# A change to a kernel

A Trainium2 kernel in raw Bass. Each change is traced through the code before it is run; then its result is given, and at the end why.

## The inputs

From the reference program:

~~~python
kernel_name = 'mk_lm_tower_d1_tok_ids512_r4_286baa'
~~~

The reference program's inputs, by name, type and shape:

~~~text
x: int32 [16, 1024]
L0_tok_emb_table: float32 [3750, 128]
L0_tok_W_e2h: float32 [128, 128]
L0_tok_b_e2h: float32 [128]
L0_tok_conv_w: float32 [6, 256, 128, 3]
L0_tok_conv_b: float32 [6, 256]
L0_tok_W_h2e: float32 [128, 128]
L0_tok_b_h2e: float32 [128]
L0_attn_Wq1: float32 [128, 128]
L0_attn_Wk1: float32 [128, 128]
L0_attn_Wq2: float32 [128, 128]
L0_attn_Wk2: float32 [128, 128]
L0_attn_Wv: float32 [128, 128]
L0_attn_Wo: float32 [128, 128]
L0_attn_gw1: float32 [8, 32]
L0_attn_gb1: float32 [32]
L0_attn_gw2: float32 [32, 16]
L0_attn_gb2: float32 [16]
L0_attn_gw3: float32 [16, 1]
L0_attn_gb3: float32 [1]
L0_ffn_ln_g: float32 [128]
L0_ffn_ln_b: float32 [128]
L0_ffn_attn_w: float32 [128, 128]
L0_ffn_attn_b: float32 [128]
L0_ffn_gate_w: float32 [8, 128]
L0_ffn_fc1_w: float32 [8, 512, 128]
L0_ffn_fc1_b: float32 [8, 512]
L0_ffn_fc2_w: float32 [8, 128, 512]
L0_ffn_fc2_b: float32 [8, 128]
L0_ffn_next_w: float32 [128, 128]
L0_ffn_next_b: float32 [128]
~~~

## The kernel

This version passes the check below. Parts that the changes do not touch are left out, as marked.

~~~python
from contextlib import ExitStack
import numpy as np
import concourse.bass as bass
from concourse import mybir
F32 = mybir.dt.float32
BF16 = mybir.dt.bfloat16
I32 = mybir.dt.int32
ALU = mybir.AluOpType
ACT = mybir.ActivationFunctionType
AX = mybir.AxisListType.X
P = 128
L = 1024
T = L // P
H = 8
HD = P // H
VW = HD + 1
U = 2 * H
STEPS = U * T
E = 8
FC = 4
WS = 4
NW = P // WS
LAYERS, TAPS = 6, 3
RING = 4
NPART = 6
KSC = NPART * HD
KST = KSC + 3
Q_PART = (0, 0, 0, 1, 1, 2)
K_PART = (0, 1, 2, 0, 1, 0)
LAG_T = T + 4
LAG_V = LAG_T + 2
CH = 256
NC = L // CH
RES = 0.7071067811865476
EPS = 1e-5
QC = L // 4
def two(kind):
    return [(kind, 0), (kind, 1)]
CONV = [("conv" + half, l, c) for l in range(LAYERS) for c in range(NC) for half in "ag"]
QK = [[("qk", a, w, k) for w in range(2) for k in range(2)] for a in range(2)]
PRE = [("gather",)] + two("embT") + two("e2h") + CONV + two("h2e") + [("ln1",)] + two("xnT") + QK[0] + two("v")
POST = ([("snap",), ("std",), ("win",), ("hid1",), ("hid2",), ("logit",), ("alpha",)] + two("attT") + two("wo")
        + [("ln2",), ("ln3",)] + two("nT") + [("attw", c) for c in range(NC)]
        + [("fc1", c, j) for c in range(NC) for j in range(2)] + [("gelu1",)]
        + [("fc2", c) for c in range(NC)] + two("next") + [("gelu2",)])
ENGINES = {
    "msplit": ("pool",), "mrow": ("pe", "act"), "unit": ("pe", "dve", "pool"), "vcopy": ("pool",), "hcopy": ("pool",), "snap": ("pool", "act"),
    "std": ("act",),
    "win": ("pe", "dve"), "hid1": ("pe", "dve"), "hid2": ("pe", "dve"), "logit": ("pe", "act", "pool"),
    "alpha": ("pe", "dve", "pool"), "attT": ("pe", "act"), "wo": ("pe", "dve"), "ln2": ("dve", "pool"),
    "ln3": ("dve", "pool"), "nT": ("pe", "act"), "attw": ("pe", "act"), "fc1": ("pe", "act"), "gelu1": ("act",),
    "fc2": ("pe", "act"), "next": ("pe", "dve"), "gelu2": ("act", "pool"), "gather": (), "embT": ("pe", "act"),
    "e2h": ("pe", "act"), "conva": ("pe", "act"), "convg": ("pe", "act", "pool"), "h2e": ("pe", "dve"),
    "ln1": ("dve", "pool"), "xnT": ("pe", "act"), "qk": ("pe", "act", "pool"), "v": ("pe", "dve"),
}
READER = {k: ("dve" if "dve" in v else "act") for k, v in ENGINES.items() if "pe" in v}
COST = {"mrow": 1, "unit": 4, "win": 5, "hid1": 9, "hid2": 9, "logit": 8, "alpha": 3, "attT": 4, "wo": 9, "nT": 4,
        "attw": 7, "fc1": 9, "fc2": 18, "next": 9, "embT": 4, "e2h": 9, "conva": 13, "convg": 13, "h2e": 9, "xnT": 4,
        "qk": 9, "v": 9}
GAP = {("std",): 2, ("win",): 2, ("hid1",): 2, ("hid2",): 2, ("logit",): 2, ("alpha",): 2, ("attT", 0): 3,
       ("wo", 0): 2, ("ln3",): 5, ("nT", 0): 6, ("attw", 0): 2, ("gelu1",): 1, ("fc2", 0): 4, ("next", 0): 2,
       ("embT", 0): 1, ("e2h", 0): 2, ("conva", 0, 0): 2, ("h2e", 1): 3, ("ln1",): 2, ("xnT", 0): 5,
       **{task: 2 for task in QK[0]}}
SLOTS = {"ln1": (2, 3, 4), "ln2": (0, 1, 2, 3, 4), "ln3": (0, 1, 2, 3), "alpha": (0, 1, 2, 3, 4),
         "gelu2": (0, 1, 2, 3, 4), "snap": (0, 1)}
def plan():
    at = {n: [] for n in range(STEPS)}
    for j in range(U):
        at[j * T].append(("mrow", j))
        at[j * T + LAG_V % T + 1].append(("unit", j))
    for n, task in {1: QK[1][0], 3: QK[1][1], 4: ("vcopy", 0), 5: QK[1][2], 9: QK[1][3], 10: ("gather",),
                    14: ("vcopy", 1)}.items():
        at[n].append(task)
    post, pre = [list(POST), T + LAG_V % T + 2], [list(PRE[1:]), T + 6]
    cost = lambda tasks: sum(COST.get(t[0], 0) for t in tasks)
    share = cost(BODY_TASKS) / (STEPS - 2 * T)
    for n in range(STEPS):
        for stage in (post, pre):
            tasks, first = stage
            while tasks and first <= n and n % T in SLOTS.get(tasks[0][0], range(T)):
                task = tasks[0]
                done = cost([t for m in range(n) for t in at[m]])
                on_pe = task[0] in COST
                if stage is pre and on_pe and at[n] and cost(at[n]) + COST[task[0]] > 18:
                    break
                if stage is pre and on_pe and done + cost(at[n]) + COST[task[0]] / 2 > share * (n + 1):
                    break
                at[n].append(tasks.pop(0))
                if task == ("wo", 1):
                    at[n].append(("hcopy",))
                first = n + (GAP.get(tasks[0], 1) if tasks else 0)
            stage[1] = first
    assert not post[0] and not pre[0], (post, pre)
    for j in range(1, U + 1):
        at[j * T - 2].append(("msplit", j))
    return at
BODY_TASKS = [("mrow", j) for j in range(U)] + [("unit", j) for j in range(U)] + QK[1] + POST + PRE
STEP = plan()
BODY = [task for n in range(STEPS) for task in STEP[n]]
TAIL = [("mrow", 0), ("unit", 0), ("unit", 1)] + POST
PHASES = {"pre": PRE, "body": BODY, "tail": TAIL}
class Side:
    def __init__(self, sems):
        self.sems = sems
    def upto(self, phase, i, eng, task):
        tasks = PHASES[phase]
        n = 0 if task is None else tasks.index(task) + 1
        count = sum(eng in ENGINES[t[0]] for t in tasks[:n])
        if phase == "pre":
            return count
        count += sum(eng in ENGINES[t[0]] for t in PRE)
        return i * sum(eng in ENGINES[t[0]] for t in BODY) + count
def tower_kernel(nc, ids, table, consts, w_e2h, b_e2h, conv_w, conv_b, w_h2e, b_h2e, wq1, wk1, wq2, wk2, wv, wo,
                 gw1, gb1, gw2, gb2, gw3, gb3, ln_g, ln_b, attn_w, attn_b, fc1_w, fc1_b, fc2_w, fc2_b,
                 next_w, next_b, out):
    NB = ids.shape[0] - 1
    with ExitStack() as ctx:
        def sb(name, shape, dt=F32):
            return ctx.enter_context(nc.sbuf_tensor(name, shape, dt))
        def sem(name):
            return ctx.enter_context(nc.semaphore(name))
        ps_s = ctx.enter_context(nc.psum_tensor("ps_s", [P, 2, L], F32))
        ps_t = ctx.enter_context(nc.psum_tensor("ps_t", [P, 2, 512], F32))
        ps_o = ctx.enter_context(nc.psum_tensor("ps_o", [P, 512], F32))
        ps_w = ctx.enter_context(nc.psum_tensor("ps_w", [P, 512], F32))
        cst = sb("cst", [P, P + NW + P])
        ident = cst[:, 0:P]
        win_mean = cst[:, P:P + NW]
        win_rep = cst[0:NW, P + NW:P + NW + P]
        ident_b = sb("ident_b", [P, P], BF16)
        cw = sb("cw", [P, LAYERS, TAPS, 2 * P])
        cb = sb("cb", [P, 2 * LAYERS])
        cb_half = sb("cb_half", [P, 2 * LAYERS])
        we2h, wh2e = sb("we2h", [P, P]), sb("wh2e", [P, P])
        wqk = sb("wqk", [P, 2, 2, P])
        wv_s, wo_s, wattn, wnext = sb("wv_s", [P, P]), sb("wo_s", [P, P]), sb("wattn", [P, P]), sb("wnext", [P, P])
        col = sb("col", [P, 2])
        row = sb("row", [P, 4, P])
        g1 = sb("g1", [H * 8, 2, P])
        g2 = sb("g2", [P, 4 * HD])
        g3 = sb("g3", [4 * HD, 4])
        g1b, g2b = sb("g1b", [P, 1]), sb("g2b", [4 * HD, 1])
        g3b, g3h = sb("g3b", [NW, 1]), sb("g3h", [NW, 1])
        rs_pow = sb("rs_pow", [P, T])
        part = sb("part", [P, 2, 2, 3, L], BF16)
        qst = sb("qst", [KST, RING, L], BF16)
        kst = sb("kst", [KST, RING, L], BF16)
        exps = sb("exps", [P, RING, L])
        junk = sb("junk", [P, 2, L], BF16)
        negmax, rowmin, sumsq = (sb(n, [P, RING, T]) for n in ("negmax", "rowmin", "sumsq"))
        mparts = sb("mparts", [P, 3, T], BF16)
        mrest = sb("mrest", [P, 2, T])
        mrow = sb("mrow", [3 * T, P], BF16)
        v_next, v_cur = sb("v_next", [P, T, H * VW]), sb("v_cur", [P, T, H * VW + 32 - VW])
        o_t = sb("o_t", [P, QC])
        o_all = sb("o_all", [P, U, T, HD])
        recip, mean_all, sq_all, dif_all = (sb(n, [P, U, T]) for n in ("recip", "mean_all", "sq_all", "dif_all"))
        gin = sb("gin", [P, T, H, 8])
        gtmp = sb("gtmp", [P, 4, U * T])
        winm = sb("winm", [H * 8, T * NW])
        hid1 = sb("hid1", [P, 2, T * NW])
        hid2 = sb("hid2", [4 * HD, 2, T * NW])
        alpha_w = sb("alpha_w", [NW, 2, T * H])
        alpha_q = sb("alpha_q", [P, T * H])
# ... lines 165 to 185 left out
        stage = sb("stage", [P, 2, 512])
        srest = ctmp[:, 0:2, :].rearrange("p a b -> p (a b)")
        s_load = sem("s_load")
        s_init = sem("s_init")
# ... lines 190 to 195 left out
        s_pv = sem("s_pv")
        s_ot = sem("s_ot")
        s_ring = [sem(f"s_ring{r}") for r in range(RING)]
        s_mrow = sem("s_mrow")
# ... lines 200 to 206 left out
        side = Side(side_sem)
        def wait_side(eng, phase, i, of, task=None):
            eng.wait_ge(side_sem[of], side.upto(phase, i, of, task))
        def wait_bank(eng, phase, i, task):
            tasks = PHASES[phase]
            before = [t for t in tasks[:tasks.index(task)] if t[0] in READER]
            if before:
                wait_side(eng, phase, i, READER[before[-1][0]], before[-1])
            elif phase == "body":
                wait_side(eng, phase, i, "act")
                wait_side(eng, phase, i, "dve")
            elif phase == "tail":
                wait_side(eng, phase, i, "act")
                wait_side(eng, phase, i, "dve")
        def wait_own(eng, phase, i, name, task):
            tasks = PHASES[phase]
            before = [t for t in tasks[:tasks.index(task)] if name in ENGINES[t[0]]]
            if before or phase != "pre":
                wait_side(eng, phase, i, name, before[-1] if before else None)
        def setup_loads(eng):
            n = 0
# ... lines 228 to 241 left out
            for dst, src in pairs:
                eng.dma_start(dst, src).then_inc(s_load, 16)
                n += 1
            return n
        N_LOADS = 15 + 4 + H + 16 + 1
        block = ctx.enter_context(nc.Block())
        @block.sync
        def _(sp):
            def settle():
                sp.nop(nofuse=True)
            sp.wait_ge(s_init, 1)
            assert setup_loads(sp) == N_LOADS
            def load_ids(b):
                sp.dma_start(idx[:, :], ids[b]).then_inc(s_idx, 16)
            def load_unit(u):
                a, h, r = u // H, u % H, u % RING
                for g in range(NPART):
                    for dst, w, c in ((qst, 0, Q_PART[g]), (kst, 1, K_PART[g])):
                        sp.dma_start(dst[HD * g:HD * g + HD, r, :], part[HD * h:HD * h + HD, a, w, c, :])\
                          .then_inc(s_ring[r], 16)
            def store_mrow(phase, i, j):
                wait_side(sp, phase, i, "act", ("mrow", j))
                settle()
                for c in range(3):
                    sp.dma_start(qst[KSC + c:KSC + c + 1, (j - 1) % RING, :].rearrange("o (t q) -> o t q", t=T),
                                 mrow[T * c:T * c + T, :]).then_inc(s_mrow, 16)
            def load_expert(phase, i, e):
                wait_side(sp, phase, i, "pe")
                settle()
                wait_side(sp, phase, i, "act")
                settle()
                for dst, src in ((fc1s[:, :], fc1_w[e]), (fc2s[:, :, :], fc2_w[e]), (fc1bs[:, :], fc1_b[e]),
                                 (fc2bs[:, :], fc2_b[e])):
                    sp.dma_start(dst, src).then_inc(s_exw, 16)
            def store_out(phase, i):
                wait_side(sp, phase, i, "pool", ("gelu2",))
                settle()
                sp.dma_start(out[i], z[:, :, :]).then_inc(s_out, 16)
            load_ids(0)
            wait_side(sp, "pre", 0, "pool", QK[0][-1])
            load_unit(0)
            with sp.Fori(0, NB // E) as group, sp.Fori(0, E) as e:
                i = group * E + e
                sp.wait_ge(s_emb, i * (16 * T) + 16 * T)
                settle()
                load_ids(i + 1)
                load_expert("body", i, e)
                for j in range(U):
                    if j:
                        sp.wait_ge(s_st, i * (2 * STEPS) + 2 * (T * (j - 3) + T - 1 + LAG_T) + 2)
                    else:
                        sp.wait_ge(s_exp, i * (2 * STEPS) + 2)
                    settle()
                    if j + 1 in (U // 2, U):
                        wait_side(sp, "body", i, "pool", QK[(j + 1) % U // H][-1])
                        settle()
                    store_mrow("body", i, j)
                    load_unit((j + 1) % U)
                    if ("gelu2",) in sum((STEP[n] for n in range(j * T, j * T + T)), []):
                        store_out("body", i)
            load_expert("tail", NB, 0)
            store_mrow("tail", NB, 0)
            store_out("tail", NB)
            sp.wait_ge(s_out, 16 * (NB + 2))
        @block.tensor
        def _(pe):
            def mm(dst, lhs, rhs, start=True, stop=True, **kw):
                return nc.tensor.matmul(dst, lhs, rhs, start=start, stop=stop, **kw)
            def scores(i, n):
                u, t = n // T, n % T
                if t == 0:
                    pe.wait_ge(s_ring[u % RING], i * (4 * 12 * 16) + 12 * 16 * (u // RING + 1))
                pe.wait_ge(s_min, i * STEPS + n + 1)
                for c in range(2):
                    last = mm(ps_s[:, n % 2, 512 * c:512 * c + 512], qst[0:KSC, u % RING, P * t:P * t + P],
                              kst[0:KSC, u % RING, 512 * c:512 * c + 512])
                last.then_inc(s_scores, 1)
            def scores_t(i, n):
                m = (n - LAG_T) % STEPS
                u, t = m // T, m % T
                if t == 0:
                    pe.wait_ge(s_mrow, i * (U * 48) + 48 * (n // T + 2))
                for c in range(2):
                    pe.wait_ge(s_exp, i * (2 * STEPS) + 2 * n + c + 1)
                    mm(ps_t[:, c, :], kst[:, u % RING, P * t:P * t + P], qst[:, u % RING, 512 * c:512 * c + 512])\
                        .then_inc(s_st, 1)
            def weighted(i, n, count=True):
                m = (n - LAG_V) % STEPS
                h, t = m // T % H, m % T
                if count:
                    pe.wait_ge(s_exp, i * (2 * STEPS) + max(2 * n, 1))
                    if t == 0:
                        pe.wait_ge(s_ot, i * U + n // T + 1)
                    if m == 0:
                        wait_side(pe, "body", i, "pool", ("vcopy", 0))
                    if m == 6 * T:
                        wait_side(pe, "body", i, "pool", ("vcopy", 1))
                for q in range(4):
                    last = mm(ps_o[32 * q:32 * q + 32, 0:QC], v_cur[:, t, VW * h:VW * h + 32],
                              exps[:, (n - 2) % RING, QC * q:QC * q + QC], start=(t == 0), stop=(t == T - 1))
                if count:
                    last.then_inc(s_pv, 1)
            def turn(src, k):
                for q in range(4):
                    last = nc.tensor.transpose(ps_w[:, P * q:P * q + P], src[:, 4 * k + q, :], ident)
                return last
            def task(phase, i, tk):
                kind = tk[0]
                if "pe" not in ENGINES[kind]:
                    return
                wait_bank(pe, phase, i, tk)
                w = lambda of, t: wait_side(pe, phase, i, of, t)
                if kind == "mrow":
                    w("pool", ("msplit", tk[1]) if tk[1] else None)
                    last = nc.tensor.transpose(ps_w[0:3 * T, 0:P // 2].bitcast(BF16),
                                               mparts[:, :, :].rearrange("p c t -> p (c t)"), ident_b[:, :])
                elif kind == "unit":
                    pe.wait_ge(s_ot, i * U + tk[1] + 1)
                    for q in range(2):
                        last = nc.tensor.transpose(ps_w[:, P * q:P * q + P], o_t[:, P * q:P * q + P], ident)
                elif kind == "win":
                    w("act", ("std",))
                    for t in range(T):
                        last = mm(ps_w[0:H * 8, NW * t:NW * t + NW], gin[:, t, :, :].rearrange("p h f -> p (h f)"),
                                  win_mean)
                elif kind == "hid1":
                    w("dve", ("win",))
                    for g in range(2):
                        last = mm(ps_w[:, CH * g:CH * g + CH], g1[:, g, :], winm[:, :])
                elif kind == "hid2":
                    w("dve", ("hid1",))
                    for g in range(2):
                        last = mm(ps_w[0:4 * HD, CH * g:CH * g + CH], g2[:, :], hid1[:, g, :])
# ... lines 375 to 421 left out
                elif kind == "embT":
                    pe.wait_ge(s_emb, (16 * T) if phase == "pre" else (i + 2) * (16 * T))
                    last = turn(emb, tk[1])
                elif kind == "e2h":
# ... lines 426 to 455 left out
                last.then_inc(side_sem["pe"], 1)
            pe.wait_ge(s_load, 16 * N_LOADS)
            pe.wait_ge(s_init, 3)
            for n in range(-((-LAG_V) % T), 0):
                weighted(0, n, count=False)
            for tk in PRE:
                task("pre", 0, tk)
            with pe.Fori(0, NB // E) as group, pe.Fori(0, E) as e:
                i = group * E + e
                for n in range(0, STEPS, 2):
                    scores(i, n)
                    scores_t(i, n)
                    scores(i, n + 1)
                    for tk in STEP[n]:
                        task("body", i, tk)
                    scores_t(i, n + 1)
                    weighted(i, n)
                    weighted(i, n + 1)
                    for tk in STEP[n + 1]:
                        task("body", i, tk)
            task("tail", NB, TAIL[0])
            for n in range(LAG_V):
                if n < LAG_T:
                    scores_t(NB, n)
                weighted(NB, n)
                if n == LAG_V % T:
                    task("tail", NB, TAIL[1])
            for tk in TAIL[2:]:
                task("tail", NB, tk)
        @block.scalar
        def _(act):
            def squares(i, n):
                r, t = n // T % RING, n % T
                if t == 0:
                    wait_side(act, "body", i, "pool", ("unit", n // T - 2) if n // T > 1 else None)
                act.wait_ge(s_max, i * STEPS + n + 1)
                act.wait_ge(s_sq, i * STEPS + n + 1)
                nc.scalar.activation(junk[:, n % 2, :], ps_s[:, n % 2, :], ACT.Exp, bias=negmax[:, r, t:t + 1],
                                     accum_out=sumsq[:, r, t:t + 1]).then_inc(s_sq, 1)
            def exp_t(i, n):
                act.wait_ge(s_pv, i * STEPS + n + 1)
                for c in range(2):
                    act.wait_ge(s_st, i * (2 * STEPS) + 2 * n + c + 1)
                    nc.scalar.activation(exps[:, n % RING, 512 * c:512 * c + 512], ps_t[:, c, :], ACT.Exp,
                                         scale=0.5).then_inc(s_exp, 1)
            def values_out(phase, i, n):
                act.wait_ge(s_pv, i * STEPS + n + 3)
                j = n // T
                wait_side(act, phase, i, "pe", ("unit", j - 1) if j else None)
                nc.scalar.activation(o_t[:, :], ps_o[:, 0:QC], ACT.Copy).then_inc(s_ot, 1)
            def ident_act(dst, src, **kw):
                return nc.scalar.activation(dst, src, ACT.Identity, **kw)
            def copy(dst, src):
                return nc.scalar.activation(dst, src, ACT.Copy)
            def task(phase, i, tk):
                kind = tk[0]
                if "act" not in ENGINES[kind]:
                    return
                w = lambda of, t: wait_side(act, phase, i, of, t)
                if "pe" in ENGINES[kind]:
                    w("pe", tk)
                if kind == "mrow":
                    j = tk[1]
                    act.wait_ge(s_mrow, i * (U * 48) + 48 * (j + 1))
                    last = copy(mrow[:, :], ps_w[0:3 * T, 0:P // 2].bitcast(BF16))
                elif kind == "snap":
                    w("pool", ("unit", 1))
                    last = nc.scalar.activation(gtmp[:, 0, :], dif_all[:, :, :].rearrange("p u t -> p (u t)"),
                                                ACT.Exp, scale=0.5)
                elif kind == "std":
                    w("pool", ("snap",))
                    for a in range(2):
                        last = nc.scalar.activation(
                            gin[:, :, :, 4 * a + 1].rearrange("p t h -> p h t"),
                            gtmp[:, 3, U * T // 2 * a:U * T // 2 * (a + 1)].rearrange("p (h t) -> p h t", h=H),
                            ACT.Sqrt)
                elif kind == "logit":
                    last = nc.scalar.activation(alpha_w[:, 0, :], ps_w[0:NW, 0:T * H], ACT.Tanh, bias=g3h[:, :],
                                                scale=0.5)
# ... lines 535 to 573 left out
                elif kind == "qk":
# ... lines 575 to 578 left out
                    elif phase == "body":
                        w("pool", None)
                    last = ident_act(stage[:, k, :], ps_w[:, :], scale=0.5 if which == 0 else 1.0)
                last.then_inc(side_sem["act"], 1)
            act.wait_ge(s_load, 16 * N_LOADS)
            act.wait_ge(s_init, 3)
            nc.scalar.activation(g3h[:, :], g3b[:, :], ACT.Copy, scale=0.5)
            nc.scalar.activation(cb_half[:, :], cb[:, :], ACT.Copy, scale=0.5).then_inc(s_init, 1)
            act.wait_ge(s_init, 4)
            act.sem_inc(s_sq, 2)
            act.sem_inc(s_exp, 2)
            act.sem_inc(s_mrow, 48)
            for tk in PRE:
                task("pre", 0, tk)
            with act.Fori(0, NB // E) as group, act.Fori(0, E) as e:
                i = group * E + e
                for n in range(0, STEPS, 2):
                    exp_t(i, n)
                    squares(i, n)
                    for tk in STEP[n]:
                        task("body", i, tk)
                    squares(i, n + 1)
                    exp_t(i, n + 1)
                    if (n + 1) % T == LAG_V % T - 1:
                        values_out("body", i, n + 1)
                    for tk in STEP[n + 1]:
                        task("body", i, tk)
            task("tail", NB, TAIL[0])
            for n in range(LAG_V):
                if n < LAG_T:
                    exp_t(NB, n)
                if n % T == LAG_V % T - 1:
                    values_out("tail", NB, n)
            for tk in TAIL[1:]:
                task("tail", NB, tk)
        @block.vector
        def _(dve):
            pos = {"n": 0, "base": 0}
            def chain(i, ins):
                pos["n"] += 1
                ins.then_inc(s_dchain, 1)
                dve.wait_ge(s_dchain, i * pos["per"] + pos["base"] + pos["n"] if pos["loop"] else pos["base"] + pos["n"])
            def row_max(i, n):
                r, t = n // T % RING, n % T
                if t == 0:
                    wait_side(dve, "body", i, "pool", ("unit", n // T - 2) if n // T > 1 else None)
                dve.wait_ge(s_scores, i * STEPS + n + 1)
                nc.vector.tensor_reduce(negmax[:, r, t:t + 1], ps_s[:, n % 2, :], axis=AX, op=ALU.max, negate=True)\
                    .then_inc(s_max, 1)
            def row_min(i, n):
                r, t = n // T % RING, n % T
                dve.wait_ge(s_sq, i * STEPS + n + 3)
                nc.vector.tensor_reduce(rowmin[:, r, t:t + 1], ps_s[:, n % 2, :], axis=AX, op=ALU.min)\
                    .then_inc(s_min, 1)
            def divide(phase, i, j):
                u = (j - 2) % U
                if j == 2:
                    wait_side(dve, phase, i, "pool", ("snap",))
                o = ps_w[:, 0:2 * P].rearrange("p (s b c) -> p b s c", s=2, b=4)
                by_tile = lambda x: x[:, u, :].rearrange("p (b s) -> p b s", s=2)
                chain(i, nc.vector.reciprocal(by_tile(recip), o[:, :, :, HD]))
                nc.vector.tensor_tensor(by_tile(mean_all), o[:, :, :, HD], by_tile(recip), ALU.mult)
                return nc.vector.tensor_tensor(
                    o_all[:, u, :, :].rearrange("p (b s) d -> p b s d", s=2), o[:, :, :, 0:HD],
                    by_tile(recip).unsqueeze(3).to_broadcast([P, 4, 2, HD]), ALU.mult)
            def moments(i, src, k):
                for t in range(T):
                    last = nc.vector.bn_stats(bn[:, t, :], src[:, t, :])
                chain(i, last)
                dve.nop(nofuse=True)
                for t in range(T):
                    last = nc.vector.bn_aggr(mv[:, k, t, :], bn[:, t, :])
                return last
            def task(phase, i, tk):
                kind = tk[0]
                if "dve" not in ENGINES[kind]:
                    return
                w = lambda of, t: wait_side(dve, phase, i, of, t)
                if "pe" in ENGINES[kind]:
                    w("pe", tk)
                four = ps_w[:, :].rearrange("p (q c) -> p q c", q=4)
                if kind == "unit":
                    last = divide(phase, i, tk[1])
                elif kind == "win":
                    last = nc.vector.tensor_copy(winm[:, :], ps_w[0:H * 8, 0:T * NW])
                elif kind == "hid1":
                    last = nc.vector.tensor_scalar(hid1[:, :, :].rearrange("p g w -> p (g w)"), ps_w[:, :],
                                                   g1b[:, :], 0.0, ALU.add, ALU.max)
                elif kind == "hid2":
                    last = nc.vector.tensor_scalar(hid2[:, :, :].rearrange("p g w -> p (g w)"), ps_w[0:4 * HD, :],
                                                   g2b[:, :], 0.0, ALU.add, ALU.max)
                elif kind == "alpha":
                    last = nc.vector.tensor_copy(alpha_q[:, :], ps_w[:, 0:T * H])
                elif kind == "wo":
                    k = 4 * tk[1]
                    if k == 0:
                        w("pool", None)
                    last = nc.vector.tensor_tensor(h2[:, k:k + 4, :], four, h_cur[:, k:k + 4, :], ALU.add)
                elif kind == "ln2":
                    w("dve", ("wo", 1))
                    last = moments(i, h2, 0)
                elif kind == "ln3":
                    w("pool", ("ln2",))
                    last = moments(i, x2, 1)
                elif kind == "next":
                    k = 4 * tk[1]
                    if k == 0:
                        dve.wait_ge(s_out, i * 16 + 16)
                    last = nc.vector.tensor_tensor(z[:, k:k + 4, :], four,
                                                   row[:, 1, :].unsqueeze(1).to_broadcast([P, 4, P]), ALU.add)
                elif kind == "h2e":
                    k = 4 * tk[1]
                    if k == 0 and phase == "body":
                        w("pool", ("hcopy",))
                    last = nc.vector.tensor_tensor(h_next[:, k:k + 4, :], four,
                                                   row[:, 0, :].unsqueeze(1).to_broadcast([P, 4, P]), ALU.add)
                elif kind == "ln1":
                    w("dve", ("h2e", 1))
                    last = moments(i, h_next, 2)
                elif kind == "v":
                    k = 4 * tk[1]
                    if k == 0 and phase == "body":
                        w("pool", ("vcopy", 1))
                    for q in range(4):
                        last = nc.vector.tensor_copy(
                            v_next[:, k + q, :].rearrange("p (h c) -> p h c", h=H)[:, :, 0:HD],
                            four[:, q, :].rearrange("p (h c) -> p h c", h=H))
                last.then_inc(side_sem["dve"], 1)
            for t in (g1, g2, g3):
                last = nc.vector.memset(t[:].rearrange("p a b -> p (a b)") if len(t.shape) == 3 else t[:, :], 0.0)
            last.then_inc(s_init, 1)
            for t in (negmax, rowmin, sumsq):
                nc.vector.memset(t[:, :, :], 0.0)
# ... lines 712 to 721 left out
            last = nc.vector.memset(kst[KSC:KST, :, :], 1.0)
            last.then_inc(s_init, 1)
            dve.sem_inc(s_min, 2)
            dve.sem_inc(s_out, 16)
            dve.wait_ge(s_load, 16 * N_LOADS)
            dve.wait_ge(s_init, 4)
            for tk in PRE:
                task("pre", 0, tk)
# ... lines 730 to 746 left out
        def _(pool):
            pos = {"n": 0, "base": 0, "loop": False, "per": 0}
            def chain(i, ins):
                pos["n"] += 1
                ins.then_inc(s_pchain, 1)
                pool.wait_ge(s_pchain, i * pos["per"] + pos["base"] + pos["n"] if pos["loop"]
                             else pos["base"] + pos["n"])
            tt = nc.gpsimd.tensor_tensor
            def ts(*args):
                pool.nop(nofuse=True)
                return nc.gpsimd.tensor_scalar(*args)
            def copy(dst, src):
                return ts(dst, src, 1.0, 1.0, ALU.mult, ALU.mult)
            def statistics(phase, i, j):
                u = (j - 2) % U
                r = u % RING
                wait_side(pool, phase, i, "dve", ("unit", j))
                pool.wait_ge(s_sq, i * STEPS + max(T * (j - 2) + T + 2, 2))
                if j == 2:
                    wait_side(pool, phase, i, "act", ("snap",))
                tt(dif_all[:, u, :], rowmin[:, r, :], negmax[:, r, :], ALU.add)
                chain(i, tt(sq_all[:, u, :], sumsq[:, r, :], recip[:, u, :], ALU.mult))
                return tt(sq_all[:, u, :], sq_all[:, u, :], recip[:, u, :], ALU.mult)
            def normalise(i, dst, src, k):
                chain(i, ts(rstd[:, k, :], mv[:, k, :, 1], 1.0, EPS, ALU.mult, ALU.add))
                chain(i, tt(rstd[:, k, :], rstd[:, k, :], rs_pow[:, :], ALU.pow))
                chain(i, tt(dst[:, :, :], src[:, :, :], mv[:, k, :, 0].unsqueeze(2).to_broadcast([P, T, P]),
                            ALU.subtract))
                return tt(dst[:, :, :], dst[:, :, :], rstd[:, k, :].unsqueeze(2).to_broadcast([P, T, P]), ALU.mult)
            def task(phase, i, tk):
                kind = tk[0]
                w = lambda of, t: wait_side(pool, phase, i, of, t)
                if kind == "gather":
                    b = 0 if phase == "pre" else i + 1
                    pool.wait_ge(s_idx, 16 if phase == "pre" else i * 16 + 32)
                    w("pe", None)
                    pool.nop(nofuse=True)
                    for t in range(T):
                        nc.gpsimd.indirect_dma_start(out=emb[:, t, :], out_offset=None, in_=table[:, :],
                                                     in_offset=bass.IndirectOffsetOnAxis(ap=idx[:, t:t + 1], axis=0))\
                            .then_inc(s_emb, 16)
                    return
                if "pool" not in ENGINES[kind]:
                    return
                wait_own(pool, phase, i, "pool", tk)
                if kind == "unit":
                    last = statistics(phase, i, tk[1])
                elif kind == "msplit":
                    j = tk[1]
                    r = (j - 1) % RING
                    pool.wait_ge(s_max, i * STEPS + T * j)
                    w("pe", ("mrow", j - 1))
                    chain(i, copy(mparts[:, 0, :], negmax[:, r, :]))
                    chain(i, tt(mrest[:, 0, :], negmax[:, r, :], mparts[:, 0, :], ALU.subtract))
                    chain(i, copy(mparts[:, 1, :], mrest[:, 0, :]))
                    last = tt(mparts[:, 2, :], mrest[:, 0, :], mparts[:, 1, :], ALU.subtract)
                elif kind == "vcopy":
                    if tk[1] == 0:
                        w("dve", None)
                        pool.wait_ge(s_pv, i * STEPS + 2)
                        last = copy(v_cur[:, :, 0:6 * VW], v_next[:, :, 0:6 * VW])
                    else:
                        pool.wait_ge(s_pv, i * STEPS + LAG_V - 1 + 3)
                        last = copy(v_cur[:, :, 6 * VW:H * VW], v_next[:, :, 6 * VW:])
                elif kind == "hcopy":
# ... lines 812 to 821 left out
                    def feature(f, fn):
                        for a in range(2):
                            last = fn(gin[:, :, :, 4 * a + f].rearrange("p t h -> p h t"), a)
                        return last
                    def of(src, a):
                        return src[:, H * a:H * a + H, :]
                    def of2(k, a):
                        return gtmp[:, k, U * T // 2 * a:U * T // 2 * (a + 1)].rearrange("p (h t) -> p h t", h=H)
# ... lines 830 to 872 left out
                elif kind == "qk":
                    _, a, which, k = tk
                    w("act", tk)
                    dst = part[:, a, which, :, 512 * k:512 * k + 512]
                    chain(i, copy(dst[:, 0, :], stage[:, k, :]))
                    chain(i, tt(srest, stage[:, k, :], dst[:, 0, :], ALU.subtract))
                    chain(i, copy(dst[:, 1, :], srest))
                    last = tt(dst[:, 2, :], srest, dst[:, 1, :], ALU.subtract)
                last.then_inc(side_sem["pool"], 1)
            for t in (v_next, v_cur, h_cur):
                nc.gpsimd.memset(t[:, :, :], 0.0)
            nc.gpsimd.memset(mparts[:, :, :], 0.0)
            last = nc.gpsimd.memset(o_all[:, :, :, :], 0.0)
            chain(0, last)
            for t in (v_next, v_cur):
                last = nc.gpsimd.memset(t[:, :, 0:H * VW].rearrange("p t (h c) -> p t h c", c=VW)[:, :, :, HD:VW],
                                        1.0)
            pool.wait_ge(s_load, 16 * N_LOADS)
            nc.gpsimd.tensor_scalar(ident_b[:, :], ident, 1.0, 1.0, ALU.mult, ALU.mult).then_inc(s_init, 1)
            pool.sem_inc(s_pv, 2)
            pool.wait_ge(s_init, 4)
            for tk in PRE:
                task("pre", 0, tk)
            per = 0
            for tk in BODY:
                per += {"msplit": 3, "unit": 1, "snap": 4, "alpha": 1, "ln2": 3, "ln3": 5, "convg": 3, "ln1": 3, "qk": 3}.get(tk[0], 0)
            pos.update(loop=True, base=pos["n"], n=0, per=per)
            with pool.Fori(0, NB // E) as group, pool.Fori(0, E) as e:
                i = group * E + e
                for n in range(STEPS):
# ... lines 903 to 908 left out
def _constants():
    c = np.zeros((P, P + NW + P), np.float32)
    c[:, 0:P] = np.eye(P)
    for q in range(P):
        c[q, P + q // WS] = 1.0 / WS
        c[q // WS, P + NW + q] = 1.0
    return c
def kernel(**inputs):
# ... lines 917 to 923 left out
    before = [(e - 1) % E for e in range(E)]
# ... lines 925 to 944 left out
    for name, v in arrays.items():
        v = np.ascontiguousarray(v)
        feed[f"in_{name}"] = v
        args[name] = nc.dram_tensor(f"in_{name}", v.shape, mybir.dt.from_np(v.dtype), kind="ExternalInput").ap()
    store = nc.dram_tensor("out_dram", (nb + 1, T, P, P), F32, kind="ExternalOutput").ap()
# ... lines 950 to 953 left out
~~~

## The check

Each version is built for the chip and then run in the instruction-level simulator with its race detector on. The run must end, and the outputs must be finite and agree with the reference within bounds. A version can fail by a data race, a semaphore race, a deadlock, NaN or inf, wrong values, a read of memory that it has not written, or a refusal by the build. The simulator fills memory that was never written with NaN and refuses most reads of bytes that still belong to an earlier tile. The race detector takes semaphore waits and drains, with what follows from them, as order. Queue order serves between TensorE's matmuls and transposes, except in the row-tile case below; on another engine it does not order a compute instruction's write after an earlier compute instruction's read, whatever the distance. It also counts as data races, when nothing orders them, two engines on one PSUM bank and 32-partition quadrant, reads included; two matmuls from different row tiles of one tiling mode into one bank and quadrant; and two Pool instructions in which different Q7 cores both read or both write the same 16 partitions, the cores being counted from each operand's start partition. A wait on an engine's compute instruction covers its earlier compute instructions. Most reads of SBUF or PSUM bytes last written under another tensor's name are refused, padding included.

## Change 1, to the kernel above

~~~diff
--- before.py
+++ after.py
@@ -44,7 +44,7 @@
         + [("fc1", c, j) for c in range(NC) for j in range(2)] + [("gelu1",)]
         + [("fc2", c) for c in range(NC)] + two("next") + [("gelu2",)])
 ENGINES = {
-    "msplit": ("pool",), "mrow": ("pe", "act"), "unit": ("pe", "dve", "pool"), "vcopy": ("pool",), "hcopy": ("pool",), "snap": ("pool", "act"),
+    "msplit": ("pool",), "mrow": ("dve",), "unit": ("dve", "pool"), "vcopy": ("pool",), "hcopy": ("pool",), "snap": ("pool", "act"),
     "std": ("act",),
     "win": ("pe", "dve"), "hid1": ("pe", "dve"), "hid2": ("pe", "dve"), "logit": ("pe", "act", "pool"),
     "alpha": ("pe", "dve", "pool"), "attT": ("pe", "act"), "wo": ("pe", "dve"), "ln2": ("dve", "pool"),
@@ -54,7 +54,7 @@
     "ln1": ("dve", "pool"), "xnT": ("pe", "act"), "qk": ("pe", "act", "pool"), "v": ("pe", "dve"),
 }
 READER = {k: ("dve" if "dve" in v else "act") for k, v in ENGINES.items() if "pe" in v}
-COST = {"mrow": 1, "unit": 4, "win": 5, "hid1": 9, "hid2": 9, "logit": 8, "alpha": 3, "attT": 4, "wo": 9, "nT": 4,
+COST = {"win": 5, "hid1": 9, "hid2": 9, "logit": 8, "alpha": 3, "attT": 4, "wo": 9, "nT": 4,
         "attw": 7, "fc1": 9, "fc2": 18, "next": 9, "embT": 4, "e2h": 9, "conva": 13, "convg": 13, "h2e": 9, "xnT": 4,
         "qk": 9, "v": 9}
 GAP = {("std",): 2, ("win",): 2, ("hid1",): 2, ("hid2",): 2, ("logit",): 2, ("alpha",): 2, ("attT", 0): 3,
@@ -62,12 +62,12 @@
        ("embT", 0): 1, ("e2h", 0): 2, ("conva", 0, 0): 2, ("h2e", 1): 3, ("ln1",): 2, ("xnT", 0): 5,
        **{task: 2 for task in QK[0]}}
 SLOTS = {"ln1": (2, 3, 4), "ln2": (0, 1, 2, 3, 4), "ln3": (0, 1, 2, 3), "alpha": (0, 1, 2, 3, 4),
-         "gelu2": (0, 1, 2, 3, 4), "snap": (0, 1)}
+         "gelu2": (0, 1, 2, 3, 4), "snap": (0, 1), "hcopy": (0, 1, 2, 3, 4)}
 def plan():
     at = {n: [] for n in range(STEPS)}
     for j in range(U):
         at[j * T].append(("mrow", j))
-        at[j * T + LAG_V % T + 1].append(("unit", j))
+        at[j * T + LAG_V % T - 1].append(("unit", j))
     for n, task in {1: QK[1][0], 3: QK[1][1], 4: ("vcopy", 0), 5: QK[1][2], 9: QK[1][3], 10: ("gather",),
                     14: ("vcopy", 1)}.items():
         at[n].append(task)
@@ -81,9 +81,7 @@
                 task = tasks[0]
                 done = cost([t for m in range(n) for t in at[m]])
                 on_pe = task[0] in COST
-                if stage is pre and on_pe and at[n] and cost(at[n]) + COST[task[0]] > 18:
-                    break
-                if stage is pre and on_pe and done + cost(at[n]) + COST[task[0]] / 2 > share * (n + 1):
+                if on_pe and (cost(at[n]) or stage is pre and done + COST[task[0]] / 2 > share * (n + 1)):
                     break
                 at[n].append(tasks.pop(0))
                 if task == ("wo", 1):
@@ -127,7 +125,6 @@
         ident = cst[:, 0:P]
         win_mean = cst[:, P:P + NW]
         win_rep = cst[0:NW, P + NW:P + NW + P]
-        ident_b = sb("ident_b", [P, P], BF16)
         cw = sb("cw", [P, LAYERS, TAPS, 2 * P])
         cb = sb("cb", [P, 2 * LAYERS])
         cb_half = sb("cb_half", [P, 2 * LAYERS])
@@ -148,9 +145,9 @@
         exps = sb("exps", [P, RING, L])
         junk = sb("junk", [P, 2, L], BF16)
         negmax, rowmin, sumsq = (sb(n, [P, RING, T]) for n in ("negmax", "rowmin", "sumsq"))
-        mparts = sb("mparts", [P, 3, T], BF16)
+        mparts = sb("mparts", [P, 4, T], BF16)
         mrest = sb("mrest", [P, 2, T])
-        mrow = sb("mrow", [3 * T, P], BF16)
+        mrow = sb("mrow", [P, 32], BF16)
         v_next, v_cur = sb("v_next", [P, T, H * VW]), sb("v_cur", [P, T, H * VW + 32 - VW])
         o_t = sb("o_t", [P, QC])
         o_all = sb("o_all", [P, U, T, HD])
@@ -260,11 +257,11 @@
                         sp.dma_start(dst[HD * g:HD * g + HD, r, :], part[HD * h:HD * h + HD, a, w, c, :])\
                           .then_inc(s_ring[r], 16)
             def store_mrow(phase, i, j):
-                wait_side(sp, phase, i, "act", ("mrow", j))
+                wait_side(sp, phase, i, "dve", ("mrow", j))
                 settle()
-                for c in range(3):
-                    sp.dma_start(qst[KSC + c:KSC + c + 1, (j - 1) % RING, :].rearrange("o (t q) -> o t q", t=T),
-                                 mrow[T * c:T * c + T, :]).then_inc(s_mrow, 16)
+                for b in range(4):
+                    sp.dma_start(qst[KSC:KST, (j - 1) % RING, :].rearrange("c (t b q) -> c t b q", t=T, b=4)[:, :, b, :],
+                                 mrow[32 * b:32 * b + 3 * T, :]).then_inc(s_mrow, 16)
             def load_expert(phase, i, e):
                 wait_side(sp, phase, i, "pe")
                 settle()
@@ -320,7 +317,7 @@
                 m = (n - LAG_T) % STEPS
                 u, t = m // T, m % T
                 if t == 0:
-                    pe.wait_ge(s_mrow, i * (U * 48) + 48 * (n // T + 2))
+                    pe.wait_ge(s_mrow, i * (U * 64) + 64 * (n // T + 2))
                 for c in range(2):
                     pe.wait_ge(s_exp, i * (2 * STEPS) + 2 * n + c + 1)
                     mm(ps_t[:, c, :], kst[:, u % RING, P * t:P * t + P], qst[:, u % RING, 512 * c:512 * c + 512])\
@@ -336,9 +333,10 @@
                         wait_side(pe, "body", i, "pool", ("vcopy", 0))
                     if m == 6 * T:
                         wait_side(pe, "body", i, "pool", ("vcopy", 1))
+                blocks = exps[:, (n - 2) % RING, :].rearrange("p (t q c) -> p q t c", t=T, q=4)
                 for q in range(4):
                     last = mm(ps_o[32 * q:32 * q + 32, 0:QC], v_cur[:, t, VW * h:VW * h + 32],
-                              exps[:, (n - 2) % RING, QC * q:QC * q + QC], start=(t == 0), stop=(t == T - 1))
+                              blocks[:, q], start=(t == 0), stop=(t == T - 1))
                 if count:
                     last.then_inc(s_pv, 1)
             def turn(src, k):
@@ -351,15 +349,7 @@
                     return
                 wait_bank(pe, phase, i, tk)
                 w = lambda of, t: wait_side(pe, phase, i, of, t)
-                if kind == "mrow":
-                    w("pool", ("msplit", tk[1]) if tk[1] else None)
-                    last = nc.tensor.transpose(ps_w[0:3 * T, 0:P // 2].bitcast(BF16),
-                                               mparts[:, :, :].rearrange("p c t -> p (c t)"), ident_b[:, :])
-                elif kind == "unit":
-                    pe.wait_ge(s_ot, i * U + tk[1] + 1)
-                    for q in range(2):
-                        last = nc.tensor.transpose(ps_w[:, P * q:P * q + P], o_t[:, P * q:P * q + P], ident)
-                elif kind == "win":
+                if kind == "win":
                     w("act", ("std",))
                     for t in range(T):
                         last = mm(ps_w[0:H * 8, NW * t:NW * t + NW], gin[:, t, :, :].rearrange("p h f -> p (h f)"),
@@ -473,14 +463,11 @@
                     weighted(i, n + 1)
                     for tk in STEP[n + 1]:
                         task("body", i, tk)
-            task("tail", NB, TAIL[0])
             for n in range(LAG_V):
                 if n < LAG_T:
                     scores_t(NB, n)
                 weighted(NB, n)
-                if n == LAG_V % T:
-                    task("tail", NB, TAIL[1])
-            for tk in TAIL[2:]:
+            for tk in TAIL:
                 task("tail", NB, tk)
         @block.scalar
         def _(act):
@@ -498,11 +485,6 @@
                     act.wait_ge(s_st, i * (2 * STEPS) + 2 * n + c + 1)
                     nc.scalar.activation(exps[:, n % RING, 512 * c:512 * c + 512], ps_t[:, c, :], ACT.Exp,
                                          scale=0.5).then_inc(s_exp, 1)
-            def values_out(phase, i, n):
-                act.wait_ge(s_pv, i * STEPS + n + 3)
-                j = n // T
-                wait_side(act, phase, i, "pe", ("unit", j - 1) if j else None)
-                nc.scalar.activation(o_t[:, :], ps_o[:, 0:QC], ACT.Copy).then_inc(s_ot, 1)
             def ident_act(dst, src, **kw):
                 return nc.scalar.activation(dst, src, ACT.Identity, **kw)
             def copy(dst, src):
@@ -514,11 +496,7 @@
                 w = lambda of, t: wait_side(act, phase, i, of, t)
                 if "pe" in ENGINES[kind]:
                     w("pe", tk)
-                if kind == "mrow":
-                    j = tk[1]
-                    act.wait_ge(s_mrow, i * (U * 48) + 48 * (j + 1))
-                    last = copy(mrow[:, :], ps_w[0:3 * T, 0:P // 2].bitcast(BF16))
-                elif kind == "snap":
+                if kind == "snap":
                     w("pool", ("unit", 1))
                     last = nc.scalar.activation(gtmp[:, 0, :], dif_all[:, :, :].rearrange("p u t -> p (u t)"),
                                                 ACT.Exp, scale=0.5)
@@ -587,7 +565,7 @@
             act.wait_ge(s_init, 4)
             act.sem_inc(s_sq, 2)
             act.sem_inc(s_exp, 2)
-            act.sem_inc(s_mrow, 48)
+            act.sem_inc(s_mrow, 64)
             for tk in PRE:
                 task("pre", 0, tk)
             with act.Fori(0, NB // E) as group, act.Fori(0, E) as e:
@@ -599,17 +577,11 @@
                         task("body", i, tk)
                     squares(i, n + 1)
                     exp_t(i, n + 1)
-                    if (n + 1) % T == LAG_V % T - 1:
-                        values_out("body", i, n + 1)
                     for tk in STEP[n + 1]:
                         task("body", i, tk)
-            task("tail", NB, TAIL[0])
-            for n in range(LAG_V):
-                if n < LAG_T:
-                    exp_t(NB, n)
-                if n % T == LAG_V % T - 1:
-                    values_out("tail", NB, n)
-            for tk in TAIL[1:]:
+            for n in range(LAG_T):
+                exp_t(NB, n)
+            for tk in TAIL:
                 task("tail", NB, tk)
         @block.vector
         def _(dve):
@@ -634,13 +606,14 @@
                 u = (j - 2) % U
                 if j == 2:
                     wait_side(dve, phase, i, "pool", ("snap",))
-                o = ps_w[:, 0:2 * P].rearrange("p (s b c) -> p b s c", s=2, b=4)
-                by_tile = lambda x: x[:, u, :].rearrange("p (b s) -> p b s", s=2)
-                chain(i, nc.vector.reciprocal(by_tile(recip), o[:, :, :, HD]))
-                nc.vector.tensor_tensor(by_tile(mean_all), o[:, :, :, HD], by_tile(recip), ALU.mult)
-                return nc.vector.tensor_tensor(
-                    o_all[:, u, :, :].rearrange("p (b s) d -> p b s d", s=2), o[:, :, :, 0:HD],
-                    by_tile(recip).unsqueeze(3).to_broadcast([P, 4, 2, HD]), ALU.mult)
+                dve.wait_ge(s_pv, i * STEPS + T * j + LAG_V % T + 2)
+                nc.vector.transpose(o_t[:, :], ps_o[:, 0:QC]).then_inc(s_ot, 1)
+                dve.wait_ge(s_ot, i * U + j + 1)
+                o = o_t[:, :].rearrange("p (t c) -> p t c", t=T)
+                chain(i, nc.vector.reciprocal(recip[:, u, :], o[:, :, HD]))
+                nc.vector.tensor_tensor(mean_all[:, u, :], o[:, :, HD], recip[:, u, :], ALU.mult)
+                return nc.vector.tensor_tensor(o_all[:, u, :, :], o[:, :, 0:HD],
+                                               recip[:, u, :].unsqueeze(2).to_broadcast([P, T, HD]), ALU.mult)
             def moments(i, src, k):
                 for t in range(T):
                     last = nc.vector.bn_stats(bn[:, t, :], src[:, t, :])
@@ -657,7 +630,12 @@
                 if "pe" in ENGINES[kind]:
                     w("pe", tk)
                 four = ps_w[:, :].rearrange("p (q c) -> p q c", q=4)
-                if kind == "unit":
+                if kind == "mrow":
+                    j = tk[1]
+                    w("pool", ("msplit", j) if j else None)
+                    dve.wait_ge(s_mrow, i * (U * 64) + 64 * (j + 1))
+                    last = nc.vector.transpose(mrow[:, :], mparts[:, :, :].rearrange("p c t -> p (c t)"))
+                elif kind == "unit":
                     last = divide(phase, i, tk[1])
                 elif kind == "win":
                     last = nc.vector.tensor_copy(winm[:, :], ps_w[0:H * 8, 0:T * NW])
@@ -795,7 +773,7 @@
                     j = tk[1]
                     r = (j - 1) % RING
                     pool.wait_ge(s_max, i * STEPS + T * j)
-                    w("pe", ("mrow", j - 1))
+                    w("dve", ("mrow", j - 1))
                     chain(i, copy(mparts[:, 0, :], negmax[:, r, :]))
                     chain(i, tt(mrest[:, 0, :], negmax[:, r, :], mparts[:, 0, :], ALU.subtract))
                     chain(i, copy(mparts[:, 1, :], mrest[:, 0, :]))
@@ -887,8 +865,8 @@
             for t in (v_next, v_cur):
                 last = nc.gpsimd.memset(t[:, :, 0:H * VW].rearrange("p t (h c) -> p t h c", c=VW)[:, :, :, HD:VW],
                                         1.0)
+            last.then_inc(s_init, 1)
             pool.wait_ge(s_load, 16 * N_LOADS)
-            nc.gpsimd.tensor_scalar(ident_b[:, :], ident, 1.0, 1.0, ALU.mult, ALU.mult).then_inc(s_init, 1)
             pool.sem_inc(s_pv, 2)
             pool.wait_ge(s_init, 4)
             for tk in PRE:
~~~

### Trace

1. Hunks in order.
- `ENGINES`: `mrow` becomes ("dve",) and `unit` becomes ("dve","pool"), so the pe, act and dve counts from `Side.upto` that include `mrow` or `unit` shift. Both lose their `COST`.
- `plan`: `unit` j moves from step 8j+7 to 8j+5, with at most one PE task per step.
- `ident_b` goes. `mparts` becomes [P,4,8] and `mrow` becomes [128,32] bf16.
- `store_mrow`: four DMAs of 16, so `s_mrow` counts by 64 in the PE and DVE waits and in the Activation prime.
- `weighted`: the moving operand is `blocks[:, q]`. PE transposes for mrow and unit go.
- Activation `values_out` and its mrow copy go. DVE gets two `nc.vector.transpose` calls, one reading `ps_o` into `o_t`.
- `msplit` waits on dve. Pool's `s_init` increment moves to the last memset. Tail loops of PE and Activation are simplified.

2. Does `plan()` still place everything, given its assert? Costs: POST 258, PRE 730, QK[1] 36, total 1024; share = 1024/112 = 9.143. POST runs snap 16, std 18, win 20, hid1 22, hid2 24, logit 26, alpha 28, attT 31-32, wo 34-35, ln2 36, ln3 41, nT 47-48, attw 50-53, fc1 54-61, gelu1 62, fc2 66-69, next 71-72, gelu2 73. PRE is a little behind pace then, and catches up at 13 per step. The last conv has done = 931, and 937.5/9.143 = 102.5, so n = 102. Then h2e 103 and 106; ln1 at 108 (108 % 8 = 4, inside its slots); xnT 113-114; qk 116, 118, 120, 122; v 123-124. The lists empty and the assert holds.

3. `s_mrow`. Primed to 64. `store_mrow` j raises it to 64(j+2). DVE mrow j waits 64(j+1), which is store j-1 complete. PE at n = 8j+4 waits 64(j+2), store j. One iteration adds 16·64 = 1024 = `U * 64`. The tail uses NB·1024+64 and NB·1024+128. All agree.

4. Row layout. DVE transposes 32x32 blocks, so `mrow[32b + 8c + t, q]` = `mparts[32b + q, c, t]`. The source rows `32*b:32*b + 24` run in order (c,t,q), as does the destination `[c, t, q]` at position 128t+32b+q. Destination partitions (3) are in dim 0 and later dims stay in the row. The sizes are 768 elements each. The fourth plane of `mparts` is read too: `memset(mparts[:, :, :])` covers it, followed by a chained wait, and mrow 0 waits for pool's PRE count.

5. Output layout. `blocks[:, q]` is [128, 8, 32], 256 elements, query 128t+32q+c; it fills `ps_o[32q:32q+32, 0:256]`. After the block transpose, `o_t[32q+c, 32t+v]` holds value v of that query, so `p (t c)` gives denominator index 16 and values 0:16 per tile. Old tile 2q+s at the same partition matches. A VectorE read of fp32 PSUM and a write to SBUF are legal; 128 and 256 (and 32) divide by 32.

6. `s_pv` and `s_ot`. `weighted(n)` leaves `s_pv` at n+3. Unit j waits 8j+8, which is `weighted(8j+5)`, where t = (8j+5-14)%8 = 7. Transpose j then makes `s_ot` j+1, and `weighted(8j+6)` waits j+1. PE therefore cannot overwrite `ps_o` during the transpose, nor access its bank. In the tail: unit 0 waits NB·128+8, unit 1 waits NB·128+16 = `weighted(NB,13)`. For j=15 of the body the wait is 128, met at n = 125.

7. Could moving the wait onto DVE make a cycle? `weighted(8j+5)` needs `scores(8j+5)`, hence `row_min(8j+3)`, plus `exp_t(8j+4)`, and side tasks of step at most 8j+4. Unit j sits in `STEP[8j+5]`. The DVE loop body is left out, but none of these needs unit j. SP's j=15 wait for `QK[0][-1]` at step 122 precedes the `scores_t(124)` need. No cycle shows.

8. `s_init`: DVE 2, pool 1 on the last memset, Activation 1. The waits for 3 and 4 are still met.

9. WAR on `mparts`: `w("dve", ("mrow", j - 1))` in msplit closes it. WAR on `mrow`: the `s_mrow` wait.

10. WAR on `o_t`, the buffer that DVE now both writes and reads. In `divide`, `nc.vector.transpose(o_t...)` is the write. The reads are `reciprocal` (chained, waited) and then two `tensor_tensor` calls reading `o[:, :, HD]` and `o[:, :, 0:HD]`. Only the last increments `side_sem["dve"]`. What orders the next unit's transpose after those two reads? DVE queue order does not count here.

11. Middle trip, j=5: pool's unit 4 (step 37) waits for dve unit 4; msplit 5 (step 38) comes later on pool; DVE mrow 5 (step 40) waits for msplit 5; unit 5 is at step 45. So the reads are ordered before the write. j=0 of iteration i: mrow 0 waits `w("pool", None)`, covering pool's unit 15. Tail unit 0: the same, through tail mrow 0. These close.

12. Tail unit 1 has no such route. `TAIL = [("mrow", 0), ("unit", 0), ("unit", 1)] + POST`: no mrow or msplit lies between the units. In `divide(tail, NB, 1)`, j is not 2, so the pool wait is skipped. `"pe" in ENGINES["unit"]` is now false, so `w("pe", tk)` is skipped. What remains is the wait on `s_pv` NB·128+16.

13. Does that wait imply the reads of unit 0 finished? PE between `weighted(NB,5)` and `weighted(NB,13)` waits only for `s_exp`, `s_ot` ≥ NB·16+1 at n = 6, and `s_mrow` (n = 4, earlier). `s_ot` is incremented by unit 0's transpose, ahead of both `tensor_tensor` reads. Activation's `exp_t(NB, n)` waits for `s_pv` and `s_st`. The chain wait of unit 0 covers `reciprocal` only. Nobody on this path waits for `("unit", 0)` on dve; pool does, but nothing from pool returns to DVE before unit 1.

14. The old code had the order: Activation's `values_out` waited for PE's unit j-1 before rewriting `o_t`, and `wait_bank` ordered `ps_w`. Those waits went with the removed blocks. The DVE tail lines are left out (lines 730 to 746); the printed `task` and `divide` supply no wait.

15. Remaining places: `recip`, `mean_all` and `o_all` use slot u = 14 then 15 in the tail, so they do not overlap. Snap at 16 precedes unit 2 at 21, guarded by `j == 2`. `statistics` waits for dve unit j and `s_sq` 8(j-2)+10, both right.

16. Weighing: layouts, counts, plan and PSUM hand-over hold. The open fault is the tail's unordered pair on `o_t`: unit 0's last two DVE reads against unit 1's transpose write. It is present on every schedule by the printed lines. The values would likely be right, so the forecast is a data race report; the doubt is the hidden DVE tail and acceptance of the differently shaped access patterns.

Verdict before the run: it fails with a data race (chance of passing: 27 in 100).

### Result

The version failed with a semaphore race.

~~~text
SemaphoreRace: Pool (I-8385) increments semaphore 101:s_init from 1 to 2 and is not ordered after SP (I-53)'s wait for it >= 1, which can be met by DVE (I-6980) (incremented it to 1) and also by this update: on hardware the wait may pass after either.
~~~

## Trying a fix

The message names SP's `sp.wait_ge(s_init, 1)` before `setup_loads`. It is meant for DVE's increment to 1 after the g1, g2 and g3 memsets, which the loads overwrite. Pool's update from 1 to 2 is now `last.then_inc(s_init, 1)` on the ones memset, placed by change 1 ahead of `pool.wait_ge(s_load, 16 * N_LOADS)`. Nothing orders it after SP's wait or DVE's first increment, so Pool could supply the 1 before g1 to g3 are cleared. The removed `ident_b` instruction incremented after the load wait, which needs SP past its own wait. Step 8 checked only totals. A repair can put that order back; waiting for the loads before the ones memset does so and keeps the increment on the memset's completion. Steps 12 and 13 hold as well: tail unit 1 rewrites `o_t` unordered after unit 0's reads, so `divide` needs a wait for DVE's earlier side tasks.

~~~diff
--- before.py
+++ after.py
@@ -607,4 +607,5 @@
                 if j == 2:
                     wait_side(dve, phase, i, "pool", ("snap",))
+                wait_own(dve, phase, i, "dve", ("unit", j))
                 dve.wait_ge(s_pv, i * STEPS + T * j + LAG_V % T + 2)
                 nc.vector.transpose(o_t[:, :], ps_o[:, 0:QC]).then_inc(s_ot, 1)
@@ -863,9 +864,9 @@
             last = nc.gpsimd.memset(o_all[:, :, :, :], 0.0)
             chain(0, last)
+            pool.wait_ge(s_load, 16 * N_LOADS)
             for t in (v_next, v_cur):
                 last = nc.gpsimd.memset(t[:, :, 0:H * VW].rearrange("p t (h c) -> p t h c", c=VW)[:, :, :, HD:VW],
                                         1.0)
             last.then_inc(s_init, 1)
-            pool.wait_ge(s_load, 16 * N_LOADS)
             pool.sem_inc(s_pv, 2)
             pool.wait_ge(s_init, 4)
~~~

Pool's increment now follows all loads, which follow SP's wait; the loads need only DVE's first increment, so no cycle arises and the total of 3 stays. `wait_own` asks only for DVE tasks already issued, using the existing phase counts, and orders the unit reads before the next write of `o_t`. The remaining risk is in the rest of a large change: the left-out DVE loop and tail, the reshaped access patterns, and any race that the early stop hid. Chance of passing: 75 in 100.

The patched version passed the check.

The run confirms that both hunks together pass; it tested neither alone, and the patched version was not run on a chip. The patch cures the race on `s_init`. Pool's two ones memsets no longer overlap the loads. `wait_own` runs in each unit, though by steps 11 and 12 only tail unit 1 lacks the order, so a wait there alone would do. "which the loads overwrite" guesses at left-out lines of `setup_loads`.

## Why change 1 failed

The message names the wait, Pool's update and DVE's. The rule behind it: an increment that can also meet a wait races when it is ordered neither after that wait nor after the increments meant to meet it. Before the change, `s_load` could fill only after SP had passed its wait, so Pool's increment came later.

The overview page of the Trainium skill says that engines run in parallel and synchronise only through semaphores, so Pool may be first on a chip. SP could then load while DVE is still zeroing. If the left-out loads fill g1 to g3, a zero written over a loaded weight would give wrong values; that was not run.

The trace in hindsight. Step 8 fell short. Its sentence "The waits for 3 and 4 are still met." is true, but it counted the total of `s_init` and passed over the printed wait for 1 in the sync block. It did not ask which increment reaches a value. Step 1 had noted the move of Pool's increment.

Steps 12 to 14 named another fault, the unordered pair on `o_t` in the tail. By the printed lines it stands, unless the left-out DVE tail waits, but no run reported it. In the patched version `wait_own` in `divide` makes unit 1 wait for unit 0's increment on `side_sem["dve"]`. Step 16 took this as the one open fault and so forecast a data race, although the set-up race is met at the start of the program.

To carry over. When an increment of a shared semaphore moves across a wait on its engine, check every threshold waited for on that semaphore, the lowest included, and ask whether the moved increment can now stand in for the one that wait was meant for.
